# A change to a kernel

A Trainium2 kernel in raw Bass. Each change is traced through the code before it is run; then its result is given, and at the end why.

## The inputs

From the reference program:

~~~python
kernel_name = 'mk_dlrm_tower_d1_rec_r8_92a173'
~~~

The reference program's inputs, by name, type and shape:

~~~text
dense_ctx: float32 [1024, 16]
ids: int32 [1024, 39]
tbl_0: float32 [125000, 16]
tbl_1: float32 [125000, 16]
tbl_2: float32 [125000, 16]
tbl_3: float32 [1000, 16]
tbl_4: float32 [125000, 16]
tbl_5: float32 [1250, 16]
tbl_6: float32 [12500, 16]
tbl_7: float32 [12500, 16]
tbl_8: float32 [1000, 16]
tbl_9: float32 [125000, 16]
tbl_10: float32 [1250, 16]
tbl_11: float32 [1000, 16]
tbl_12: float32 [1000, 16]
tbl_13: float32 [1250, 16]
tbl_14: float32 [1250, 16]
tbl_15: float32 [1250, 16]
tbl_16: float32 [125000, 16]
tbl_17: float32 [12500, 16]
tbl_18: float32 [12500, 16]
tbl_19: float32 [125000, 16]
tbl_20: float32 [1250, 16]
tbl_21: float32 [12500, 16]
tbl_22: float32 [1250, 16]
tbl_23: float32 [1250, 16]
tbl_24: float32 [1250, 16]
tbl_25: float32 [1250, 16]
tbl_26: float32 [125000, 16]
tbl_27: float32 [12500, 16]
tbl_28: float32 [125000, 16]
tbl_29: float32 [1250, 16]
tbl_30: float32 [12500, 16]
tbl_31: float32 [125000, 16]
tbl_32: float32 [1250, 16]
tbl_33: float32 [1000, 16]
tbl_34: float32 [125000, 16]
tbl_35: float32 [125000, 16]
tbl_36: float32 [1250, 16]
tbl_37: float32 [1000, 16]
tbl_38: float32 [125000, 16]
W_top1: float32 [400, 512]
b_top1: float32 [512]
W_top2: float32 [512, 256]
b_top2: float32 [256]
W_top3: float32 [256, 1]
L0_rec_W0: float32 [128, 1521]
L0_rec_b0: float32 [128]
L0_rec_W1: float32 [128, 4992]
L0_rec_b1: float32 [128]
L0_rec_W2: float32 [128, 4992]
L0_rec_b2: float32 [128]
~~~

## The kernel

This version passes the check below. Lines that stand in the diff are not repeated here, as marked.

~~~python
from contextlib import ExitStack
import numpy as np
import concourse.bass as bass
from concourse import mybir
F32 = mybir.dt.float32
F32R = mybir.dt.float32r
I32 = mybir.dt.int32
U32 = mybir.dt.uint32
ALU = mybir.AluOpType
ACT = mybir.ActivationFunctionType
AX = mybir.AxisListType
P = 128
NF = 39
D = 16
H = 128
B = 1024
GROUP = 128
GROUPS = B // GROUP
BLOCK = 32
BLOCKS = GROUP // BLOCK
COLS = BLOCK * D
TILE = P // D
TILES = BLOCK // TILE
PAIRS = TILES // 2
CHUNKS = 10
STEPS = PAIRS * CHUNKS
SHIFTS = NF // 2 + 1
ROWS0 = 3 * NF
CHUNKS0 = -(-SHIFTS // 3)
NP2 = NF + 1
FIELDS = [range(4 * c, min(4 * c + 4, NF)) for c in range(CHUNKS)]
ACT_CHUNKS = (1, 3, 5, 7, 9)
TERMS = sum(len(FIELDS[c]) for c in ACT_CHUNKS)
DVE_UPTO, ACT_UPTO = [0], [0]
for c, f in enumerate(FIELDS):
# ... lines 36 to 47 stand in the diff
    return (2 * c + q) % PARTS
def rows0(c):
    return NF * len(shifts0(c))
def build(nc, t):
    ctx = ExitStack()
    with ctx:
        def sb(name, shape, dt=F32):
            return ctx.enter_context(nc.sbuf_tensor(name, shape, dt))
        def ps(name, shape):
            return ctx.enter_context(nc.psum_tensor(name, shape, F32))
        def sem(name):
            return ctx.enter_context(nc.semaphore(name))
# ... lines 60 to 67 stand in the diff
        bias1 = sb("bias1", [P, H])
        bias2 = sb("bias2", [P, 1])
        bias2_sum = sb("bias2_sum", [P, 1])
        wt1 = sb("wt1", [P, 3, 512])
        wt1_dense = sb("wt1_dense", [D, 512])
        wt2 = sb("wt2", [P, 4, 256])
        wt3 = sb("wt3", [P, 2])
        bt1 = sb("bt1", [P, 4])
# ... lines 76 to 91 stand in the diff
        z_top = sb("z_top", [P, 3, GROUP])
        dense = sb("dense", [D, GROUP])
        h1 = sb("h1", [P, 4, GROUP])
        h2 = sb("h2", [P, 2, GROUP])
        y = sb("y", [1, GROUP])
        parts = [ps(f"part{i}", [P, 512]) for i in range(PARTS)]
        ps_x1 = ps("ps_x1", [P, 512])
        ps_misc = ps("ps_misc", [P, 512])
        ps_top = ps("ps_top", [P, 512])
        s_w1 = sem("w1_loaded")
        s_w0 = sem("w0_loaded")
        s_const = sem("constants_loaded")
        s_top_w = sem("top_weights_loaded")
        s_ids = sem("ids_loaded")
        s_gathered = sem("tables_gathered")
# ... lines 107 to 112 stand in the diff
        s_turned = sem("x0_turned")
        s_x0 = sem("x0_ready")
        s_turned_t = sem("x0_t_turned")
        s_x0t = sem("x0_t_ready")
# ... lines 117 to 122 stand in the diff
        s_x1lo = sem("x1_lo_ready")
        s_z0 = sem("z0_ready")
        s_part = sem("part_full")
        s_acc = sem("vector_terms_added")
        s_term = sem("scalar_terms_ready")
        s_tree = sem("gpsimd_sums")
        s_folds = sem("vector_folds")
        s_x2 = sem("x2_ready")
        s_p2 = sem("pair_sums_done")
        s_p2out = sem("pair_sums_stored")
        s_ztop = sem("z_top_copies")
        s_z2 = sem("z2_done")
        s_z2out = sem("z2_stored")
        s_dense = sem("dense_loaded")
        s_h1 = sem("h1_done")
        s_h1out = sem("h1_stored")
        s_h2 = sem("h2_done")
        s_h2out = sem("h2_stored")
        s_y = sem("y_done")
        s_yout = sem("y_copied")
        s_stored = sem("y_written")
        s_met = sem("transposes_begun")
        s_begun = sem("gathers_begun")
        def some(count):
            return not isinstance(count, int) or count > 0
        def tile(q, n):
            return slice((2 * n + q) * P, (2 * n + q + 1) * P)
        block = ctx.enter_context(nc.Block())
        @block.sync
        def _(sp):
            sp.dma_start(ids[:], t["ids"][0:GROUP, :]).then_inc(s_ids, 16)
            sp.dma_start(ident[:], t["ident"]).then_inc(s_const, 16)
            sp.dma_start(own_row[:], t["own_row"]).then_inc(s_const, 16)
            sp.dma_start(bias0[:], t["b0"]).then_inc(s_const, 16)
# ... lines 157 to 164 stand in the diff
            sp.dma_start(wt2[:], t["wt2"]).then_inc(s_top_w, 16)
            sp.dma_start(wt3[:], t["wt3"]).then_inc(s_top_w, 16)
            sp.dma_start(bt1[:], t["bt1"]).then_inc(s_top_w, 16)
            sp.dma_start(bt2[:], t["bt2"]).then_inc(s_top_w, 16)
            def shift(m):
                sp.wait_ge(s_x0, m + 1)
                for c in range(CHUNKS0):
# ... lines 172 to 197 stand in the diff
        @block.gpsimd
        def _(pool):
            def gather(fields):
                for f in fields:
                    pool.indirect_dma_start(
                        out=gathered[:, f, :], out_offset=None, in_=t[f"tbl_{f}"],
                        in_offset=bass.IndirectOffsetOnAxis(ap=ids[:, f:f + 1].bitcast(U32), axis=0),
                    ).then_inc(s_gathered, 16)
            def spread(par, m):
                pool.wait_ge(s_x0t, m + 1)
                if some(TILES * (m - 1)):
                    pool.wait_ge(s_p2, TILES * (m - 1))
                for i in range(TILES):
                    ins = pool.tensor_tensor(
                        x0_blocks[par][:, i, 0:NF, :],
                        x0_t[par][:, i, :].unsqueeze(2).to_broadcast([P, NF, TILE]),
# ... lines 214 to 240 stand in the diff
            pool.wait_ge(s_const, 16 * 5)
            for par in range(2):
# ... lines 243 to 282 stand in the diff
                               ACT.Copy).then_inc(s_x0t, 1)
            def store_x1(par, m):
                act.wait_ge(s_l0, CHUNKS0 * (m + 1))
                if some(m):
                    act.wait_ge(s_z0, m)
                act.activation(x1_hi[par][:], ps_x1[:], ACT.Identity, bias=bias0[:]).then_inc(s_x1hi, 1)
                act.activation(x1[:], ps_x1[:], ACT.Identity, bias=bias0[:]).then_inc(s_x1, 1)
            def store_pair_sums(i, col):
                act.wait_ge(s_p2, i + 1)
                act.activation(pair_sums[:, :, bass.ds(col, TILE)],
                               ps_misc[:, 0:NP2 * TILE].rearrange("p (j b) -> p j b", b=TILE),
                               ACT.Copy).then_inc(s_p2out, 1)
            def multiply(v, c, p, par):
                for q in range(2):
                    act.wait_ge(s_part, 2 * v + 1 + q)
                    for n, j in enumerate(FIELDS[c]):
                        act.activation(terms[p][q][:, ACT_UPTO[c] // 2 + n, :], parts[bank(c, q)][:, n * H:(n + 1) * H],
                                       ACT.Copy, scale=x0_t[par][:, 2 * p + q, j:j + 1]).then_inc(s_term, 1)
            def store_z1(g):
                act.wait_ge(s_p2out, (g + 1) * GROUP // TILE)
                act.activation(z_top[:, 1, :], pair_sums[:, NF, :], ACT.Copy).then_inc(s_ztop, 1)
            def store_z2(g):
                act.wait_ge(s_z2, g + 1)
                act.activation(z_top[:, 2, :], ps_top[:, 0:GROUP], ACT.Identity,
                               bias=bias2_sum[:]).then_inc(s_z2out, 1)
            def store_h1(g):
                act.wait_ge(s_h1, g + 1)
                for i in range(4):
                    act.activation(h1[:, i, :], ps_top[:, i * GROUP:(i + 1) * GROUP], ACT.Relu,
                                   bias=bt1[:, i:i + 1]).then_inc(s_h1out, 1)
            def store_h2(g):
                act.wait_ge(s_h2, g + 1)
                for i in range(2):
                    act.activation(h2[:, i, :], ps_top[:, i * GROUP:(i + 1) * GROUP], ACT.Relu,
                                   bias=bt2[:, i:i + 1]).then_inc(s_h2out, 1)
            def store_y(g):
                act.wait_ge(s_y, g + 1)
                if some(16 * g):
                    act.wait_ge(s_stored, 16 * g)
                act.activation(y[:], ps_top[0:1, 0:GROUP], ACT.Copy).then_inc(s_yout, 1)
            act.wait_ge(s_const, 16 * 5)
            act.mul(bias2_sum[:], bias2[:], float(D)).then_inc(s_b2, 1)
            act.wait_ge(s_b2, 1)
            act.wait_ge(s_w1, 16)
# ... lines 327 to 333 stand in the diff
                    n = BLOCKS * g + blk
                    more = not (last and blk == BLOCKS - 1)
                    for s in range(STEPS):
# ... lines 337 to 355 stand in the diff
                            act.wait_ge(s_z0, n + 1)
                            if not first:
                                act.wait_ge(s_h1, g)
                            act.activation(z_top[:, 0, :], z0[:], ACT.Copy).then_inc(s_ztop, 1)
                        if not first:
                            if blk == 0 and s == 18:
                                store_z2(g - 1)
                            if blk == 1 and s == TOP1_AT[-1] + 1:
                                store_h1(g - 1)
                            if blk == 2 and s == 11:
                                store_h2(g - 1)
                            if blk == 3 and s == 8:
                                store_y(g - 1)
            group(0, True, False)
            with act.Fori(1, GROUPS - 1) as g:
                group(g, False, False)
            group(GROUPS - 1, False, True)
            for q in range(2):
                store_pair_sums(B // TILE - 2 + q, GROUP - (2 - q) * TILE)
            store_z1(GROUPS - 1)
            store_z2(GROUPS - 1)
            store_h1(GROUPS - 1)
            store_h2(GROUPS - 1)
            store_y(GROUPS - 1)
        @block.vector
        def _(dve):
            def product(m, c):
                k = CHUNKS0 * m + c
# ... lines 384 to 395 stand in the diff
                dve.tensor_tensor(x1_lo[par][:], x1[:], x1_hi[par][:].bitcast(F32),
                                  ALU.subtract).then_inc(s_x1lo, 1)
# ... lines 398 to 407 stand in the diff
                    dve.wait_ge(s_acc, PER_PAIR * (u + 1) - 1 + q)
                    dve.tensor_tensor(x[:, 12:16, :], x[:, 12:16, :], x[:, 16:20, :], ALU.add).then_inc(s_folds, 1)
            def add_terms(u, c, p, par):
                k = PER_PAIR * u + DVE_UPTO[c]
                for n, j in enumerate(FIELDS[c]):
                    for q in range(2):
                        if n == 0:
                            dve.wait_ge(s_part, 2 * (CHUNKS * u + c) + 1 + q)
                        if c or n:
                            dve.wait_ge(s_acc, k + 2 * n + q - 1)
                        total = terms[p][q][:, TERMS, :]
                        dve.scalar_tensor_tensor(
                            out=total, in0=parts[bank(c, q)][:, n * H:(n + 1) * H],
# ... lines 421 to 431 stand in the diff
            dve.wait_ge(s_x0t, 1)
            def group(g, first, last):
                for blk in range(BLOCKS):
                    n = BLOCKS * g + blk
                    more = not (last and blk == BLOCKS - 1)
                    for s in range(STEPS):
                        p, c = divmod(s, CHUNKS)
                        if c not in ACT_CHUNKS:
# ... lines 440 to 452 stand in the diff
                                dve.wait_ge(s_ztop, 2 * g + 1)
                            sum_x1(n + 1, BLOCK * ((blk + 1) % BLOCKS))
            group(0, True, False)
            with dve.Fori(1, GROUPS - 1) as g:
                group(g, False, False)
            group(GROUPS - 1, False, True)
            fold_late(PAIRS * BLOCKS * GROUPS - 1, 1)
        @block.tensor
        def _(pe):
            def turn_x0(blk, m):
# ... lines 463 to 489 stand in the diff
                f = slice(FIELDS[c][0], FIELDS[c][-1] + 1)
                for q in range(2):
                    q2 = 1 - q
                    back = (PARTS + 1 - 2 * q) // 2
                    c2, u2 = (c - back) % CHUNKS, u - (c < back)
                    if c2 in ACT_CHUNKS:
                        count = 2 * TERMS * u2 + ACT_UPTO[c2 + 1] - len(FIELDS[c2]) * (1 - q2)
                        if some(count):
                            pe.wait_ge(s_term, count)
                    else:
                        count = PER_PAIR * u2 + DVE_UPTO[c2 + 1] - 1 + q2
                        if some(count):
                            pe.wait_ge(s_acc, count)
                    out = parts[bank(c, q)][:, 0:w]
                    hi = x1_hi[par][:, tile(q, p)]
                    lo = x1_lo[par][:, tile(q, p)]
                    pe.matmul(out, hi, w1_hi[:, f, :], start=True, stop=False)
                    pe.matmul(out, hi, w1_lo[:, f, :], start=False, stop=False)
                    if c == 0 and p == 0 and q == 0:
                        pe.wait_ge(s_x1lo, u // PAIRS + 1 if isinstance(u, int) else block_count[0])
                    pe.matmul(out, lo, w1_hi[:, f, :], start=False, stop=True).then_inc(s_part, 1)
            def sum_pairs(i, par, k, p, q, m):
                pe.wait_ge(s_x2, i + 1)
                if some(i):
                    pe.wait_ge(s_p2out, i)
                pe.matmul(ps_misc[:, 0:NP2 * TILE], terms[p][q][:, 0, :],
                          x0_blocks[par][:, k, :, :].rearrange("p j b -> p (j b)"), start=True,
                          stop=True).then_inc(s_p2, 1)
            def z2(g, js):
                if js[0] == 0:
                    pe.wait_ge(s_p2out, (g + 1) * GROUP // TILE)
                    if some(g):
                        pe.wait_ge(s_yout, g)
                for j in js:
                    ins = pe.matmul(ps_top[:, 0:GROUP], w2[:, j, :], pair_sums[:, j, :], start=(j == 0),
                                    stop=(j == NF - 1))
                if js[-1] == NF - 1:
                    ins.then_inc(s_z2, 1)
            def top1(g, i, last):
                if i == 0:
                    pe.wait_ge(s_z2out, g + 1)
                    pe.wait_ge(s_ztop, 2 * g + 2)
                    pe.wait_ge(s_dense, 16 * (g + 1))
                out = ps_top[:, i * GROUP:(i + 1) * GROUP]
                for k in range(3):
                    pe.matmul(out, wt1[:, k, i * P:(i + 1) * P], z_top[:, k, :], start=(k == 0), stop=False)
                ins = pe.matmul(out, wt1_dense[:, i * P:(i + 1) * P], dense[:], start=False, stop=True)
                if i == 3:
                    ins.then_inc(s_h1, 1)
            def top2(g, i):
                if i == 0:
                    pe.wait_ge(s_h1out, 4 * (g + 1))
                for k in range(4):
                    ins = pe.matmul(ps_top[:, i * GROUP:(i + 1) * GROUP], wt2[:, k, i * P:(i + 1) * P],
                                    h1[:, k, :], start=(k == 0), stop=(k == 3))
                if i == 1:
                    ins.then_inc(s_h2, 1)
            def top3(g):
                pe.wait_ge(s_h2out, 2 * (g + 1))
                for k in range(2):
                    ins = pe.matmul(ps_top[0:1, 0:GROUP], wt3[:, k:k + 1], h2[:, k, :], start=(k == 0),
                                    stop=(k == 1))
                ins.then_inc(s_y, 1)
            erow_count = [1]
            block_count = [1]
# ... lines 555 to 563 stand in the diff
            Z2_STEP = 6
            def group(g, first, last):
                for blk in range(BLOCKS):
# ... lines 567 to 595 stand in the diff
                                top2(g - 1, (s - 5) // 2)
                            if blk == 3 and s == 5:
                                top3(g - 1)
                    if more:
                        pe.wait_ge(s_x1hi, n + 2)
            group(0, True, False)
            with pe.Fori(1, GROUPS - 1) as g:
                group(g, False, False)
            group(GROUPS - 1, False, True)
            g = GROUPS - 1
            for q in range(2):
                sum_pairs(B // TILE - 2 + q, 1, 2 + q, 1, q, 0)
            z2(g, range(NF))
            for i in range(4):
                top1(g, i, True)
            for i in range(2):
                top2(g, i)
            top3(g)
def kernel(**inputs):
    import concourse.bacc as bacc
    from concourse.bass_utils import run_bass_kernel_spmd as run
    x = {k: np.asarray(v) for k, v in inputs.items()}
    first = np.tile(np.arange(NF), 3 * CHUNKS0)
    shift = np.repeat(np.arange(3 * CHUNKS0), NF)
    second = (first + shift) % NF
    W0 = x["L0_rec_W0"].reshape(H, NF, NF)
    used = (shift < SHIFTS)[:, None]
    w0 = np.where(used, W0[:, first, second].T, np.float32(0))
    mirror = np.where(used & (shift > 0)[:, None], W0[:, second, first].T, np.float32(0))
    def chunks0(a):
        return a.reshape(CHUNKS0, ROWS0, H).transpose(1, 0, 2)
    arrays = {
        "ids": x["ids"],
        "dense": x["dense_ctx"].T,
        "ident": np.eye(P, dtype=np.float32),
        "own_row": np.repeat(np.eye(TILE, dtype=np.float32), D, axis=0),
        "w0": chunks0(w0),
        "w0_mirror": chunks0(mirror),
        "w1": x["L0_rec_W1"].reshape(H, NF, H).transpose(2, 1, 0),
        "w2": x["L0_rec_W2"].reshape(H, NF, H).transpose(2, 1, 0),
        "b0": x["L0_rec_b0"].reshape(H, 1),
        "b1": x["L0_rec_b1"].reshape(1, H),
        "b2": x["L0_rec_b2"].reshape(H, 1),
        "wt1": x["W_top1"][:3 * P].reshape(3, P, 512).transpose(1, 0, 2),
        "wt1_dense": x["W_top1"][3 * P:],
        "wt2": x["W_top2"].reshape(4, P, 256).transpose(1, 0, 2),
        "wt3": x["W_top3"].reshape(2, P).T,
        "bt1": x["b_top1"].reshape(4, P).T,
        "bt2": x["b_top2"].reshape(2, P).T,
    }
    arrays.update({f"tbl_{f}": x[f"tbl_{f}"] for f in range(NF)})
    nc = bacc.Bacc("TRN2", target_bir_lowering=False, num_devices=1)
    given, t = {}, {}
    for name, a in arrays.items():
        a = np.ascontiguousarray(a)
        given[f"in_{name}"] = a
        t[name] = nc.dram_tensor(f"in_{name}", a.shape, mybir.dt.from_np(a.dtype), kind="ExternalInput").ap()
    t["y"] = nc.dram_tensor("out_y", (1, B), F32, kind="ExternalOutput").ap()
    build(nc, t)
    r = run(nc, [given], core_ids=[0])
    return r.results[0]["out_y"].reshape(B, 1)
~~~

## The check

Each version is built for the chip and then run in the instruction-level simulator with its race detector on. The run must end, and the outputs must be finite and agree with the reference within bounds. A version can fail by a data race, a semaphore race, a deadlock, NaN or inf, wrong values, a read of memory that it has not written, or a refusal by the build. The simulator fills memory that was never written with NaN and refuses most reads of bytes that still belong to an earlier tile. The race detector takes semaphore waits and drains, with what follows from them, as order. Queue order serves between TensorE's matmuls and transposes, except in the row-tile case below; on another engine it does not order a compute instruction's write after an earlier compute instruction's read, whatever the distance. It also counts as data races, when nothing orders them, two engines on one PSUM bank and 32-partition quadrant, reads included; two matmuls from different row tiles of one tiling mode into one bank and quadrant; and two Pool instructions in which different Q7 cores both read or both write the same 16 partitions, the cores being counted from each operand's start partition. A wait on an engine's compute instruction covers its earlier compute instructions. Most reads of SBUF or PSUM bytes last written under another tensor's name are refused, padding included.

## Change 1, to the kernel above

~~~diff
--- before.py
+++ after.py
@@ -36,12 +36,14 @@
     DVE_UPTO.append(DVE_UPTO[-1] + 2 * len(f) * (c not in ACT_CHUNKS))
     ACT_UPTO.append(ACT_UPTO[-1] + 2 * len(f) * (c in ACT_CHUNKS))
 PER_PAIR = DVE_UPTO[-1]
-PRODUCTS_AT = {2: [0], 6: [1, 2], 8: [3, 4], 12: [5, 6]}
-LAYER0_AT = {5: [0], 8: [1], 9: [2], 11: [3], 12: [4], 15: [5], 16: [6]}
-PROD_BUFS = 3
+PRODUCT_AT = {0: 0, 2: 1, 4: 2, 6: 3, 8: 4, 10: 5, 12: 6}
+HIGH_AT = {1: 0, 3: 1, 5: 2, 7: 3, 9: 4, 11: 5, 13: 6}
+LOW_AT = {2: 0, 4: 1, 6: 2, 8: 3, 10: 4, 12: 5, 14: 6}
+LAYER0_AT = {5: 0, 7: 1, 9: 2, 11: 3, 13: 4, 15: 5, 16: 6}
 TOP1_AT = [2, 4, 6, 13]
 PARTS = 5
-GATHERS = 8
+EARLY = [range(0, 5), range(5, 10)]
+REST = [range(i, min(i + 6, NF)) for i in range(10, NF, 6)]
 def shifts0(c):
     return range(3 * c, min(3 * c + 3, SHIFTS))
 def bank(c, q):
@@ -60,8 +62,8 @@
         w1_hi = sb("w1_hi", [P, NF, H], F32R)
         w1_lo = sb("w1_lo", [P, NF, H], F32R)
         w2 = sb("w2", [P, NF, H])
-        w0 = sb("w0", [ROWS0, CHUNKS0, H])
-        w0_mirror = sb("w0_mirror", [ROWS0, CHUNKS0, H])
+        w0_hi = sb("w0_hi", [ROWS0, CHUNKS0, H], F32R)
+        w0_lo = sb("w0_lo", [ROWS0, CHUNKS0, H], F32R)
         ident = sb("ident", [P, P])
         own_row = sb("own_row", [P, TILE])
         bias0 = sb("bias0", [P, 1])
@@ -76,16 +78,19 @@
         bt2 = sb("bt2", [P, 2])
         ids = sb("ids", [P, NF], I32)
         gathered = sb("gathered", [P, NF, D])
-        e_rows = sb("e_rows", [P, D, ROWS0])
+        e_rows = sb("e_rows", [P, D, NF])
         x0 = sb("x0", [ROWS0, COLS])
         x0_shifted = sb("x0_shifted", [ROWS0, CHUNKS0, COLS])
         x0_t = [sb(f"x0_t{i}", [P, TILES, NF]) for i in range(2)]
         x0_blocks = [sb(f"x0_blocks{i}", [P, TILES, NP2, TILE]) for i in range(2)]
-        prods = [sb(f"prods{i}", [ROWS0, COLS]) for i in range(PROD_BUFS)]
+        prods = [sb(f"prods{i}", [ROWS0, COLS]) for i in range(2)]
+        prods_hi = [sb(f"prods_hi{i}", [ROWS0, COLS], F32R) for i in range(2)]
+        prods_lo = [sb(f"prods_lo{i}", [ROWS0, COLS], F32R) for i in range(2)]
         x1 = sb("x1", [P, COLS])
         x1_hi = [sb(f"x1_hi{i}", [P, COLS], F32R) for i in range(2)]
         x1_lo = [sb(f"x1_lo{i}", [P, COLS], F32R) for i in range(2)]
         terms = [[sb(f"terms{i}{q}", [P, TERMS + 1, H]) for q in range(2)] for i in range(2)]
+        w0_raw, w0_mirror = (x[0:ROWS0, 0:CHUNKS0, :] for x in terms[0])
         pair_sums = sb("pair_sums", [P, NP2, GROUP])
         w1_raw = pair_sums
         z0 = sb("z0", [P, GROUP])
@@ -107,6 +112,8 @@
         s_w1hi = sem("w1_hi_ready")
         s_w1lo = sem("w1_lo_ready")
         s_w0sum = sem("w0_folded")
+        s_w0hi = sem("w0_hi_ready")
+        s_w0lo = sem("w0_lo_ready")
         s_b2 = sem("bias2_sum_ready")
         s_ones = sem("own_row_columns_ready")
         s_erows = sem("e_rows_ready")
@@ -117,6 +124,8 @@
         s_blocks = sem("x0_blocks_ready")
         s_shifted = [sem(f"x0_shifted{c}_loaded") for c in range(CHUNKS0)]
         s_prods = sem("products_ready")
+        s_high = sem("products_hi_ready")
+        s_low = sem("products_lo_ready")
         s_l0 = sem("layer0_matmuls")
         s_x1 = sem("x1_ready")
         s_x1hi = sem("x1_hi_ready")
@@ -157,8 +166,8 @@
             sp.dma_start(bias1[:], t["b1"].to_broadcast([P, H])).then_inc(s_const, 16)
             sp.dma_start(bias2[:], t["b2"]).then_inc(s_const, 16)
             sp.dma_start(w1_raw[:, 0:NF, :], t["w1"]).then_inc(s_w1, 16)
-            sp.dma_start(w0[:], t["w0"]).then_inc(s_w0, 16)
-            sp.dma_start(w0_mirror[:], t["w0_mirror"]).then_inc(s_w0, 16)
+            sp.dma_start(w0_raw, t["w0"]).then_inc(s_w0, 16)
+            sp.dma_start(w0_mirror, t["w0_mirror"]).then_inc(s_w0, 16)
             sp.dma_start(w2[:], t["w2"]).then_inc(s_top_w, 16)
             sp.dma_start(wt1[:], t["wt1"]).then_inc(s_top_w, 16)
             sp.dma_start(wt1_dense[:], t["wt1_dense"]).then_inc(s_top_w, 16)
@@ -172,26 +181,33 @@
                     for i, s in enumerate(shifts0(c)):
                         sp.dma_start(x0_shifted[i * NF:(i + 1) * NF, c, :],
                                      x0[s:s + NF, :]).then_inc(s_shifted[c], 16)
-            def group(g, first, last):
+            def group(g, first, last, before_last):
                 n = BLOCKS * g
-                if not last:
-                    sp.wait_ge(s_gathered, (g + 1) * NF * 16)
-                    sp.dma_start(ids[:], t["ids"][bass.ds((g + 1) * GROUP, GROUP), :]).then_inc(s_ids, 16)
-                for blk in range(BLOCKS - 1):
-                    shift(n + blk + 1)
+                shift(n + 2)
+                shift(n + 3)
+                if not (last or before_last):
+                    shift(n + 4)
+                    sp.wait_ge(s_gathered, (g + 2) * NF * 16)
+                    sp.dma_start(ids[:], t["ids"][bass.ds((g + 2) * GROUP, GROUP), :]).then_inc(s_ids, 16)
+                elif before_last:
+                    shift(n + 4)
                 if not first:
                     sp.wait_ge(s_h1, g)
                 sp.dma_start(dense[:], t["dense"][:, bass.ds(g * GROUP, GROUP)]).then_inc(s_dense, 16)
                 if not last:
-                    shift(n + BLOCKS)
+                    shift(n + 5)
                 if not first:
                     sp.wait_ge(s_yout, g)
                     sp.dma_start(t["y"][:, bass.ds((g - 1) * GROUP, GROUP)], y[:]).then_inc(s_stored, 16)
+            sp.wait_ge(s_gathered, NF * 16)
+            sp.dma_start(ids[:], t["ids"][GROUP:2 * GROUP, :]).then_inc(s_ids, 16)
             shift(0)
-            group(0, True, False)
-            with sp.Fori(1, GROUPS - 1) as g:
-                group(g, False, False)
-            group(GROUPS - 1, False, True)
+            shift(1)
+            group(0, True, False, False)
+            with sp.Fori(1, GROUPS - 2) as g:
+                group(g, False, False, False)
+            group(GROUPS - 2, False, False, True)
+            group(GROUPS - 1, False, True, False)
             sp.wait_ge(s_yout, GROUPS)
             sp.dma_start(t["y"][:, B - GROUP:B], y[:]).then_inc(s_stored, 16)
             sp.wait_ge(s_stored, 16 * GROUPS)
@@ -214,27 +230,30 @@
                         own_row[:].unsqueeze(1).to_broadcast([P, NF, TILE]), ALU.mult)
                 ins.then_inc(s_blocks, 1)
             def sums_early(u, i):
-                k = 10 * u
+                k = 12 * u
                 for q, x in enumerate(terms[i]):
-                    pool.wait_ge(s_folds, 4 * u + 1 + q)
+                    pool.wait_ge(s_term, 2 * TERMS * u + ACT_UPTO[4] - 4 * (1 - q))
+                    pool.tensor_tensor(x[:, 0:4, :], x[:, 0:4, :], x[:, 4:8, :], ALU.add).then_inc(s_tree, 1)
+                for q, x in enumerate(terms[i]):
+                    pool.wait_ge(s_tree, k + 1 + q)
                     pool.wait_ge(s_term, 2 * TERMS * u + ACT_UPTO[6] - 4 * (1 - q))
                     pool.tensor_tensor(x[:, 0:4, :], x[:, 0:4, :], x[:, 8:12, :], ALU.add).then_inc(s_tree, 1)
                 for q, x in enumerate(terms[i]):
-                    pool.wait_ge(s_tree, k + 1 + q)
+                    pool.wait_ge(s_tree, k + 3 + q)
                     pool.tensor_tensor(x[:, 0:2, :], x[:, 0:2, :], x[:, 2:4, :], ALU.add).then_inc(s_tree, 1)
                 for q, x in enumerate(terms[i]):
-                    pool.wait_ge(s_tree, k + 3 + q)
+                    pool.wait_ge(s_tree, k + 5 + q)
                     pool.tensor_tensor(x[:, 0, :], x[:, 0, :], x[:, 1, :], ALU.add).then_inc(s_tree, 1)
             def sums_late(u, i):
-                k = 10 * u
+                k = 12 * u + 8
                 for q, x in enumerate(terms[i]):
-                    pool.wait_ge(s_folds, 4 * u + 3 + q)
+                    pool.wait_ge(s_folds, 2 * u + 1 + q)
                     pool.tensor_tensor(x[:, 12:14, :], x[:, 12:14, :], x[:, 14:16, :], ALU.add).then_inc(s_tree, 1)
                 for q, x in enumerate(terms[i]):
-                    pool.wait_ge(s_tree, k + 7 + q)
+                    pool.wait_ge(s_tree, k + 1 + q)
                     pool.tensor_tensor(x[:, 12, :], x[:, 12, :], x[:, 13, :], ALU.add).then_inc(s_tree, 1)
                 for q, x in enumerate(terms[i]):
-                    pool.wait_ge(s_tree, k + 9 + q)
+                    pool.wait_ge(s_tree, k + 3 + q)
                     pool.tensor_tensor(x[:, 0, :], x[:, 0, :], x[:, 12, :], ALU.add).then_inc(s_x2, 1)
             pool.wait_ge(s_ids, 16)
             gather(range(NF))
@@ -243,40 +262,56 @@
                 for i in range(TILES):
                     pool.tensor_copy(x0_blocks[par][:, i, NF, :], own_row[:]).then_inc(s_ones, 1)
             spread(0, 0)
-            def group(g, last):
+            def gather_first(g):
+                pool.wait_ge(s_ids, 16 * (g + 1))
+                pool.wait_ge(s_erows, g)
+                pool.sem_inc(s_begun, 1)
+                gather(EARLY[0])
+            gather_first(1)
+            gather(EARLY[1])
+            def group(g, last, before_last):
                 for blk in range(BLOCKS):
                     n = BLOCKS * g + blk
                     for p in range(PAIRS):
                         i = PAIRS * blk + p
-                        if not last and i * GATHERS < NF:
-                            if i == 0:
-                                pool.wait_ge(s_ids, 16 * (g + 2))
-                                pool.wait_ge(s_erows, g + 1)
-                                pool.sem_inc(s_begun, 1)
-                            gather(range(i * GATHERS, min(NF, (i + 1) * GATHERS)))
+                        if not last and i < len(REST):
+                            gather(REST[i])
+                        if not last and not before_last and blk == BLOCKS - 1:
+                            if p == 0:
+                                gather_first(g + 2)
+                            else:
+                                gather(EARLY[p])
                         sums_early(PAIRS * n + p, p)
                         sums_late(PAIRS * n + p, p)
                         if p == 0 and not (last and blk == BLOCKS - 1):
                             spread((blk + 1) % 2, n + 1)
-            group(0, False)
-            with pool.Fori(1, GROUPS - 1) as g:
-                group(g, False)
-            group(GROUPS - 1, True)
+            group(0, False, False)
+            with pool.Fori(1, GROUPS - 2) as g:
+                group(g, False, False)
+            group(GROUPS - 2, False, True)
+            group(GROUPS - 1, True, False)
         @block.scalar
         def _(act):
             def erows(g):
                 act.wait_ge(s_gathered, (g + 1) * NF * 16)
                 if some(BLOCKS * g):
                     act.wait_ge(s_turned, BLOCKS * g)
-                act.activation(e_rows[:].rearrange("p d (r j) -> p d r j", r=3),
-                               gathered[:].rearrange("p j d -> p d j").unsqueeze(2).to_broadcast([P, D, 3, NF]),
-                               ACT.Copy).then_inc(s_erows, 1)
+                act.activation(e_rows[:], gathered[:].rearrange("p j d -> p d j"), ACT.Copy).then_inc(s_erows, 1)
             def store_x0(m):
                 act.wait_ge(s_turned, m + 1)
                 if some(CHUNKS0 * m):
                     act.wait_ge(s_prods, CHUNKS0 * m)
                 src = ps_misc[0:ROWS0, :].rearrange("p (d b) -> p b d", d=D)
                 act.activation(x0[:].rearrange("p (b d) -> p b d", d=D), src, ACT.Copy).then_inc(s_x0, 1)
+            def high(m, c):
+                k = CHUNKS0 * m + c
+                act.wait_ge(s_prods, k + 1)
+                if c >= 2:
+                    act.wait_ge(s_l0, k - 1)
+                elif some(m):
+                    act.wait_ge(s_l0, CHUNKS0 * m)
+                r = rows0(c)
+                act.activation(prods_hi[c % 2][0:r, :], prods[c % 2][0:r, :], ACT.Copy).then_inc(s_high, 1)
             def store_x0t(par, m):
                 act.wait_ge(s_turned_t, m + 1)
                 act.activation(x0_t[par][:].rearrange("p i j -> p (i j)"), ps_misc[:, 0:TILES * NF],
@@ -327,7 +362,12 @@
             act.activation(w1_hi[:], w1_raw[:, 0:NF, :], ACT.Copy).then_inc(s_w1hi, 1)
             erows(0)
             store_x0(0)
+            act.wait_ge(s_w0sum, 1)
+            act.activation(w0_hi[:], w0_raw, ACT.Copy).then_inc(s_w0hi, 1)
             store_x0t(0, 0)
+            for c in range(CHUNKS0):
+                high(0, c)
+            store_x0(1)
             store_x1(0, 0)
             def group(g, first, last):
                 for blk in range(BLOCKS):
@@ -337,19 +377,21 @@
                         p, c = divmod(s, CHUNKS)
                         if c in ACT_CHUNKS:
                             multiply(STEPS * n + s, c, p, blk % 2)
-                        if s == 0 and more:
-                            store_x0(n + 1)
-                        if s in (7, 8) and not (first and blk == 0):
-                            col = (BLOCK * blk - BLOCK + (s - 5) * TILE) % GROUP
-                            store_pair_sums(TILES * n - 9 + s, col)
+                        if s in HIGH_AT and more:
+                            high(n + 1, HIGH_AT[s])
+                        if s == 15 and not (last and blk >= BLOCKS - 2):
+                            store_x0(n + 2)
+                        if s in (9, 10) and not (first and blk == 0):
+                            col = (BLOCK * blk - BLOCK + (s - 7) * TILE) % GROUP
+                            store_pair_sums(TILES * n - 11 + s, col)
                         if s == 4 and more:
                             store_x0t((blk + 1) % 2, n + 1)
-                        if s == 8 and blk == 0 and not first:
+                        if s == 10 and blk == 0 and not first:
                             store_z1(g - 1)
                         if s == 16 and more:
                             store_x1((blk + 1) % 2, n + 1)
-                        if s in (17, 18):
-                            store_pair_sums(TILES * n + s - 17, BLOCK * blk + (s - 17) * TILE)
+                        if s in (18, 19):
+                            store_pair_sums(TILES * n + s - 18, BLOCK * blk + (s - 18) * TILE)
                         if s == 14 and blk == 2 and not last:
                             erows(g + 1)
                         if s == 6 and blk == 3:
@@ -384,12 +426,14 @@
                 dve.wait_ge(s_shifted[c], 16 * len(shifts0(c)) * (m + 1))
                 if c == 0:
                     dve.wait_ge(s_x0, m + 1)
-                if c >= PROD_BUFS:
-                    dve.wait_ge(s_l0, k + 1 - PROD_BUFS)
-                elif some(m):
-                    dve.wait_ge(s_l0, CHUNKS0 * m)
                 r = rows0(c)
-                dve.tensor_tensor(prods[c % PROD_BUFS][0:r, :], x0_shifted[0:r, c, :], x0[0:r, :], ALU.mult).then_inc(s_prods, 1)
+                dve.tensor_tensor(prods[c % 2][0:r, :], x0_shifted[0:r, c, :], x0[0:r, :], ALU.mult).then_inc(s_prods, 1)
+            def low(m, c):
+                dve.wait_ge(s_high, CHUNKS0 * m + c + 1)
+                dve.wait_ge(s_prods, CHUNKS0 * m + c + 1)
+                r = rows0(c)
+                dve.tensor_tensor(prods_lo[c % 2][0:r, :], prods[c % 2][0:r, :], prods_hi[c % 2][0:r, :].bitcast(F32),
+                                  ALU.subtract).then_inc(s_low, 1)
             def split_x1(par, m):
                 dve.wait_ge(s_x1, m + 1)
                 dve.wait_ge(s_x1hi, m + 1)
@@ -398,10 +442,6 @@
             def sum_x1(m, col):
                 dve.tensor_reduce(z0[:, bass.ds(col, BLOCK)], x1[:].rearrange("p (b d) -> p b d", d=D),
                                   AX.X, ALU.add).then_inc(s_z0, 1)
-            def fold_early(u, p):
-                for q, x in enumerate(terms[p]):
-                    dve.wait_ge(s_term, 2 * TERMS * u + ACT_UPTO[4] - 4 * (1 - q))
-                    dve.tensor_tensor(x[:, 0:4, :], x[:, 0:4, :], x[:, 4:8, :], ALU.add).then_inc(s_folds, 1)
             def fold_late(u, p):
                 for q, x in enumerate(terms[p]):
                     dve.wait_ge(s_term, 2 * TERMS * (u + 1) - 3 * (1 - q))
@@ -421,11 +461,16 @@
                             scalar=x0_t[par][:, 2 * p + q, j:j + 1], in1=total if c or n else bias1[:],
                             op0=ALU.mult, op1=ALU.add).then_inc(s_acc, 1)
             dve.wait_ge(s_w0, 32)
-            dve.tensor_tensor(w0[:], w0[:], w0_mirror[:], ALU.add).then_inc(s_w0sum, 1)
+            dve.tensor_tensor(w0_raw, w0_raw, w0_mirror, ALU.add).then_inc(s_w0sum, 1)
             dve.wait_ge(s_w1hi, 1)
             dve.tensor_tensor(w1_lo[:], w1_raw[:, 0:NF, :], w1_hi[:].bitcast(F32), ALU.subtract).then_inc(s_w1lo, 1)
+            dve.wait_ge(s_w0hi, 1)
+            dve.tensor_tensor(w0_lo[:], w0_raw, w0_hi[:].bitcast(F32), ALU.subtract).then_inc(s_w0lo, 1)
+            product(0, 0)
             for c in range(CHUNKS0):
-                product(0, c)
+                if c + 1 < CHUNKS0:
+                    product(0, c + 1)
+                low(0, c)
             split_x1(0, 0)
             sum_x1(0, 0)
             dve.wait_ge(s_const, 16 * 5)
@@ -440,13 +485,13 @@
                             add_terms(PAIRS * n + p, c, p, blk % 2)
                         if c == 0 and not (first and blk == 0 and s == 0):
                             fold_late(PAIRS * n + p - 1, 1 - p)
-                        if c == 4:
-                            fold_early(PAIRS * n + p, p)
                         if not more:
                             continue
-                        for c0 in PRODUCTS_AT.get(s, ()):
-                            product(n + 1, c0)
-                        if s == 17:
+                        if s in PRODUCT_AT:
+                            product(n + 1, PRODUCT_AT[s])
+                        if s in LOW_AT:
+                            low(n + 1, LOW_AT[s])
+                        if s == 16:
                             split_x1((blk + 1) % 2, n + 1)
                         if s == 18:
                             if blk == BLOCKS - 1:
@@ -463,27 +508,32 @@
                 pe.wait_ge(s_erows, m // BLOCKS + 1 if isinstance(m, int) else erow_count[0])
                 if some(m):
                     pe.wait_ge(s_x0t, m)
-                if some(TILES * (m - 1) - 2):
-                    pe.wait_ge(s_p2out, TILES * (m - 1) - 2)
+                if some(TILES * (m - 2)):
+                    pe.wait_ge(s_p2out, TILES * (m - 2))
                 pe.sem_inc(s_met, 1)
                 r = slice(BLOCK * blk, BLOCK * (blk + 1))
                 for d in range(D):
-                    ins = pe.transpose(ps_misc[0:ROWS0, d * BLOCK:(d + 1) * BLOCK], e_rows[r, d, :], ident[r, r])
+                    ins = pe.transpose(ps_misc[0:ROWS0, d * BLOCK:(d + 1) * BLOCK],
+                                       e_rows[r, d, :].unsqueeze(1).to_broadcast([BLOCK, 3, NF]), ident[r, r])
                 ins.then_inc(s_turned, 1)
             def turn_x0t(m):
                 pe.wait_ge(s_x0, m + 1)
+                if some(TILES * (m - 1) - 2):
+                    pe.wait_ge(s_p2out, TILES * (m - 1) - 2)
                 pe.sem_inc(s_met, 1)
                 for i in range(TILES):
                     ins = pe.transpose(ps_misc[:, i * NF:(i + 1) * NF], x0[0:NF, i * P:(i + 1) * P],
                                        ident[0:NF, 0:NF])
                 ins.then_inc(s_turned_t, 1)
             def layer0(m, c):
-                pe.wait_ge(s_prods, CHUNKS0 * m + c + 1)
-                if c == 0:
-                    if some(m):
-                        pe.wait_ge(s_x1, m)
+                if c == 0 and some(m):
+                    pe.wait_ge(s_x1, m)
                 r = rows0(c)
-                pe.matmul(ps_x1[:], w0[0:r, c, :], prods[c % PROD_BUFS][0:r, :], start=(c == 0),
+                pe.wait_ge(s_high, CHUNKS0 * m + c + 1)
+                pe.matmul(ps_x1[:], w0_hi[0:r, c, :], prods_hi[c % 2][0:r, :], start=(c == 0), stop=False)
+                pe.matmul(ps_x1[:], w0_lo[0:r, c, :], prods_hi[c % 2][0:r, :], start=False, stop=False)
+                pe.wait_ge(s_low, CHUNKS0 * m + c + 1)
+                pe.matmul(ps_x1[:], w0_hi[0:r, c, :], prods_lo[c % 2][0:r, :], start=False,
                           stop=(c == CHUNKS0 - 1)).then_inc(s_l0, 1)
             def layer1(u, c, p, par):
                 w = len(FIELDS[c]) * H
@@ -555,9 +605,11 @@
             pe.wait_ge(s_const, 16 * 5)
             turn_x0(0, 0)
             turn_x0t(0)
+            pe.wait_ge(s_w0lo, 1)
             pe.wait_ge(s_w0sum, 1)
             for c in range(CHUNKS0):
                 layer0(0, c)
+            turn_x0(1, 1)
             pe.wait_ge(s_x1hi, 1)
             pe.wait_ge(s_w1lo, 1)
             pe.wait_ge(s_top_w, 16 * 7)
@@ -567,29 +619,30 @@
                     n = BLOCKS * g + blk
                     more = not (last and blk == BLOCKS - 1)
                     par, nxt = blk % 2, (blk + 1) % 2
-                    erow_count[0] = g + 1 + (blk + 1) // BLOCKS
+                    erow_count[0] = g + 1 + (blk + 2) // BLOCKS
                     block_count[0] = n + 1
                     for s in range(STEPS):
                         p, c = divmod(s, CHUNKS)
                         layer1(PAIRS * n + p, c, p, par)
-                        if s == 0 and more:
-                            turn_x0((blk + 1) % BLOCKS, n + 1)
-                        if more:
-                            for c0 in LAYER0_AT.get(s, ()):
-                                layer0(n + 1, c0)
-                        if s in (7, 8) and not (first and blk == 0):
-                            if s == 7 and more:
+                        if s == 15 and not (last and blk >= BLOCKS - 2):
+                            turn_x0((blk + 2) % BLOCKS, n + 2)
+                        if s in LAYER0_AT and more:
+                            layer0(n + 1, LAYER0_AT[s])
+                        if s in (9, 10) and not (first and blk == 0):
+                            if s == 9 and more:
                                 pe.wait_ge(s_x0t, n + 2)
-                            sum_pairs(TILES * n - 9 + s, nxt, s - 5, 1, s - 7, n - 1)
+                            sum_pairs(TILES * n - 11 + s, nxt, s - 7, 1, s - 9, n - 1)
                         if s == 3 and more:
                             turn_x0t(n + 1)
-                        if s in (17, 18):
-                            if s == 17:
+                        if s in (18, 19):
+                            if s == 18:
                                 pe.wait_ge(s_blocks, n + 1)
-                            sum_pairs(TILES * n + s - 17, par, s - 17, 0, s - 17, n)
+                                if not (last and blk >= BLOCKS - 2):
+                                    pe.wait_ge(s_x0, n + 3)
+                            sum_pairs(TILES * n + s - 18, par, s - 18, 0, s - 18, n)
                         if not first:
-                            if blk == 0 and 10 <= s < 17:
-                                z2(g - 1, range((s - 10) * Z2_STEP, min(NF, (s - 9) * Z2_STEP)))
+                            if blk == 0 and 11 <= s < 18:
+                                z2(g - 1, range((s - 11) * Z2_STEP, min(NF, (s - 10) * Z2_STEP)))
                             if blk == 1 and s in TOP1_AT:
                                 top1(g - 1, TOP1_AT.index(s), last)
                             if blk == 2 and s in (5, 7):
~~~

### Trace

1. Hunks in order.
- Constants: products, highs, lows and layer-0 steps become one chunk per step. `PROD_BUFS` and `GATHERS` go, `EARLY` and `REST` arrive.
- Tensors: `w0_hi`/`w0_lo` (F32R) replace `w0`/`w0_mirror`, which become views of `terms[0]`. `e_rows` shrinks to NF columns. `prods`, `prods_hi` and `prods_lo` have two buffers each.
- Semaphores: `s_w0hi`, `s_w0lo`, `s_high`, `s_low` are new.
- SP: ids load two groups ahead, shifts n+2 to n+5 per group.
- Pool: the first fold moves here, 12 `s_tree` counts per pair, early gathers.
- ACT: `high`, earlier `store_x0`, pair-sum stores at 9/10 and 18/19.
- DVE: `product` loses its `s_l0` waits, `low` is added, `fold_early` goes, and the prologue is rewritten.
- PE: three layer-0 matmuls per chunk, `turn_x0` one block earlier, moved `sum_pairs` and z2.

2. Space. `e_rows` falls by 4992 bytes and product buffers grow from 6144 to 12288, net +1152 per partition. The declared shapes add up to about 203,600 bytes, against roughly 212,992 usable. It fits.

3. Does the alias of `w0_raw` on `terms[0][0]` collide? CHUNKS0 = 7 and TERMS+1 = 20, so the view fits. The first ACT term write to slot 0 waits on `s_part` for chunk 1. PE reached that matmul only after `pe.wait_ge(s_w0lo, 1)`. That covers DVE's reads and, through `s_w0hi`, ACT's read. DVE's accumulated total is slot 19, outside slots 0 to 6. Closed.

4. ps_misc. At block n the order is `turn_x0t(n+1)` at 3, sums 4n-2 and 4n-1 at 9 and 10, `turn_x0(n+2)` at 15, sums 4n and 4n+1 at 18 and 19. `turn_x0t(m)` waits `s_p2out` >= 4(m-1)-2 = 4n-2, which covers sum 4n-3, the last of block n-1. `turn_x0(m)` waits 4(m-2) = 4n, covering sum 4n-1. Step 18 waits `s_x0` >= n+3, and step 9 waits `s_x0t` >= n+2. For n=0, `turn_x0t(1)` follows `turn_x0(1)` and waits `s_x0` >= 2. In the last group, block 30 skips both `turn_x0(32)` and its wait. Closed.

5. `e_rows` and gathers. `erows(g+1)` at block 2, step 14 waits `s_turned` >= 4(g+1). `turn_x0(4g+3)` ran at block 1, step 15, giving exactly 4g+4. `turn_x0(4g+4)` at block 2, step 15 uses `erow_count` g+1+(2+2)//4 = g+2. `REST` has five ranges (10-16 to 34-39), issued at i=0..4, so the last precedes the sums of block 2. `gather_first(g+2)` at block 3 waits `s_ids` >= 16(g+3). SP has made one initial, one prologue and g+1 group loads, also g+3. Early increments of `s_gathered` follow both waiters: ACT's through `s_erows`, SP's through `s_ids`. SP's `shift(n+4)` needs `store_x0(n+4)` from block 2, step 15, with no dependence on Pool's block 3. No cycle and no semaphore race here.

6. Pool sums. `sums_early` makes 8 `s_tree` increments with waits k+1, k+3, k+5. `sums_late` uses base 12u+8 and makes 4, with waits k+1, k+3. `s_folds` is now 2 per pair, matched by `2 * u + 1 + q`. The counts agree.

7. `high` and `low` buffers. `high(m,c)` for c >= 2 waits `s_l0` >= 7m+c-1, meaning `layer0(m,c-2)` is done. That one waited `s_low`, so DVE's read of `prods_hi` is finished too. `low` writes `prods_lo[c % 2]` after `s_high` k+1, which inherits the same wait. Steps interlock without a cycle: `high` 6 at step 13 needs `layer0` 4 at PE step 13, which needs `low` 4 at DVE step 10. Closed.

8. `prods[c % 2]` has two readers, `high` on ACT and `low` on DVE, and `product(m,c+2)` overwrites it. The removed lines `dve.wait_ge(s_l0, k + 1 - PROD_BUFS)` and the `some(m)` branch were `product`'s own waits for that release. What remains in `product` is `s_shifted[c]`, plus `s_x0` for c == 0. ACT's read is covered because `low(c)` waited `s_high` before the overwrite. What orders DVE's own read in `low(c)` before the write?

9. Middle trip, n >= 1. `low(0)` is issued at step 2 and `product(2)` at step 4. In between, `add_terms` for chunk 4 runs. Its operation n=1, q=0 waits `s_acc` >= k+1, the increment of chunk 4's first operation, issued after `low(0)`. A wait on an engine's compute instruction covers its earlier compute instructions, so the read is finished. At step 10, c=0 has the same n=1 wait. `low(6)` at 14 and the next `product(0)` at 0 are separated by the terms of steps 16 and 18. Steady state closes.

10. Prologue. The code is `product(0, 0)`, then per c `product(0, c + 1)` and `low(0, c)`. By hand: P0 writes prods[0], P1 writes prods[1], L0 reads prods[0], P2 writes prods[0], L1 reads prods[1], P3 writes prods[1], and so on to L6. No `add_terms` sits here.
- P2 waits only `s_shifted[2]` >= 48, raised by SP's DMAs out of `x0` for block 0. Those depend on `s_x0`, not on L0.
- L0's completion is `s_low` = 1, which DVE never waits on. L0's own waits were on `s_high` >= 1 and `s_prods` >= 1, both met before L0 ran, and DVE's earlier waits do not cover L0 either.
- P3 after L1 is alike: L1's waits are `s_prods` >= 2 and `s_high` >= 2, and P3 adds only `s_shifted[3]`.
So could the DVE queue itself serve? The check says queue order outside TensorE does not order a write after an earlier read. The Trainium skill's Vector page calls the DRAIN a start gap, not a data-visibility fence. The accesses overlap on partitions 0 to 116, all 512 columns, so this is an unordered write after read.

11. Can a hidden line rescue it? Every wait of `product` and `low` is in the printed hunk, and `k` is left unused. The prologue from `dve.wait_ge(s_w0, 32)` to `sum_x1(0, 0)` is printed too, with no drain or `s_low` wait.

12. Remaining places. The F32R operands are written as F32R by an ACT activation or a DVE subtract, as `x1_hi` and `x1_lo` are. The last chunk has 78 rows in all three matmuls. z2 at 11 to 17 follows the store at 10 and ends before the write at 18. Values appear right, since P2's actual writes trail L0's reads in time. The missing order is on every schedule, so the forecast is a data race between `low(0, 0)` reading `prods[0]` and `product(0, 2)` writing it.

Verdict before the run: it fails with a data race (chance of passing: 7 in 100).

### Result

The version was refused by the build.

~~~text
AssertionError: matmul: the stationary operand (lhsT) lowers to [[624, 32], [0, 3], [1, 39]], which must be a [K, M] pattern with exactly one free dimension (got 3 dims including the partition dim); slice or rearrange lhsT so its free dims merge (the compiler back end: "RHS AP can only have one free dimension")
  line 707, in kernel: build(nc, t)
  line 505, in build: @block.tensor
  line 606, in _: turn_x0(0, 0)
  line 516, in turn_x0: ins = pe.transpose(ps_misc[0:ROWS0, d * BLOCK:(d + 1) * BLOCK],
~~~

## Trying a fix

The build refuses the first `turn_x0(0, 0)`: its stationary operand lowers to `[[624, 32], [0, 3], [1, 39]]`. The row of 624 is 16 × 39, the narrowed `e_rows`; the step 0 with count 3 is the `to_broadcast` that change 1 put into `pe.transpose`. A repeated dimension cannot merge with the 39 columns, so two free dimensions remain where one is allowed. The repair must supply 117 stored, adjacent columns. Three separate transposes would start outputs at partitions 39 and 78, off the 32-partition tile starts, so ACT must write the copies into a wide `e_rows` again. The trace missed this. Its steps 8 to 11 do hold for a second fault: nothing orders the read in `low(0, 0)` before the write in `product(0, 2)`. A wait on `s_low` in `product` supplies that.

~~~diff
--- before.py
+++ after.py
@@ -79,5 +79,5 @@
         ids = sb("ids", [P, NF], I32)
         gathered = sb("gathered", [P, NF, D])
-        e_rows = sb("e_rows", [P, D, NF])
+        e_rows = sb("e_rows", [P, D, ROWS0])
         x0 = sb("x0", [ROWS0, COLS])
         x0_shifted = sb("x0_shifted", [ROWS0, CHUNKS0, COLS])
@@ -297,5 +297,7 @@
                 if some(BLOCKS * g):
                     act.wait_ge(s_turned, BLOCKS * g)
-                act.activation(e_rows[:], gathered[:].rearrange("p j d -> p d j"), ACT.Copy).then_inc(s_erows, 1)
+                act.activation(e_rows[:].rearrange("p d (r j) -> p d r j", r=3),
+                               gathered[:].rearrange("p j d -> p d j").unsqueeze(2).to_broadcast([P, D, 3, NF]),
+                               ACT.Copy).then_inc(s_erows, 1)
             def store_x0(m):
                 act.wait_ge(s_turned, m + 1)
@@ -427,4 +429,8 @@
                 if c == 0:
                     dve.wait_ge(s_x0, m + 1)
+                if c >= 2:
+                    dve.wait_ge(s_low, k - 1)
+                elif some(m):
+                    dve.wait_ge(s_low, CHUNKS0 * m)
                 r = rows0(c)
                 dve.tensor_tensor(prods[c % 2][0:r, :], x0_shifted[0:r, c, :], x0[0:r, :], ALU.mult).then_inc(s_prods, 1)
@@ -514,6 +520,5 @@
                 r = slice(BLOCK * blk, BLOCK * (blk + 1))
                 for d in range(D):
-                    ins = pe.transpose(ps_misc[0:ROWS0, d * BLOCK:(d + 1) * BLOCK],
-                                       e_rows[r, d, :].unsqueeze(1).to_broadcast([BLOCK, 3, NF]), ident[r, r])
+                    ins = pe.transpose(ps_misc[0:ROWS0, d * BLOCK:(d + 1) * BLOCK], e_rows[r, d, :], ident[r, r])
                 ins.then_inc(s_turned, 1)
             def turn_x0t(m):
~~~

The stationary operand becomes 117 adjacent columns, the form that passed before change 1. The wide tensor adds 4992 bytes, about 208,600 in all against roughly 212,992, so padding has some 4,400 to use. Each new `s_low` wait asks for `low(m, c - 2)`, or for the whole previous block, issued earlier on DVE in the prologue and in every step, so it cannot deadlock. The remaining risk is an untested hazard in the moved schedule or in the F32R layer-0 matmuls. Chance of passing: 80 in 100.

The patched version passed the check.

The run confirms that the operand and the rest of the patched program pass; it was not run on a chip. The operand fault is cured by giving up the narrow `e_rows`. "ACT must write the copies" is too strong: DVE could write them. Nor must 117 adjacent columns be stored: by the message it is a single free dimension that is asked for, not a step of 1, and the copies could also be made after a 39-column transpose, by DMAs between rows of `x0`. No run tested the `s_low` waits alone. In the steady blocks DVE's `s_acc` waits already gave that order, so a wait in the prologue loop would have served.

## Why change 1 failed

The Trainium skill's TensorE page gives a transpose as `out = in.T @ identity` and a matmul as `lhsT.T @ rhs`, so the data is the stationary operand. The rule that it has exactly one free dimension comes from the message. Before the change ScalarE stored the three copies in `erows`, and the transpose read plain `e_rows[r, d, :]`, elements at step 1.

On a chip. The build refuses this version, so no program exists and nothing reaches a chip.

The trace in hindsight. Step 1 is where it went wrong. It notes that `e_rows` shrinks, but of `turn_x0` it records only "`turn_x0` one block earlier", leaving out the new operand `.unsqueeze(1).to_broadcast([BLOCK, 3, NF])`. Of `e_rows`, step 5 checks only the order of the writes and reads, and step 12 checks dtypes and row counts. ROWS0 = 117 output rows against NF = 39 stored columns would have led straight to the zero step.

The race of steps 8 to 10 is a separate fault that no run showed, because the build stopped first. By the printed code and the check's rule it stands. The patched version lacks it: `dve.wait_ge(s_low, k - 1)` asks for 1 at k = 2. Step 12 forecast that race as the outcome, although a build refusal precedes any run.

To carry over. When a change gives a transpose or matmul (outside `perf_mode=DoubleRow`, which takes a 3D pattern) a new stationary operand, by a broadcast, a slice or a rearrangement, write out its [step, count] list and check that its free dimensions merge into one. A zero-step repeat in front of stored columns does not merge with them.
